# Cross-attention, then layer-normed self-attention with top-two expert values and outputs

A Trainium2 kernel in raw Bass, and a series of changes to it. Each change is traced through the code, then its result is given.

The kernel handles 32 sequences of 56 tokens in 16 pairs, first with cross-attention over `ctx` and then with a second attention stage whose gates pick two of eight experts per head. In the second stage a full `iteration(i)` runs the front half of pair i, the back half of pair i - 1 and the normalisation and gates of pair i + 1; the first two and last two calls are unrolled around a `Fori` loop. The tensor engine writes scores, values and outputs into hand-assigned banks of `ps`, ScalarE evacuates and exponentiates, and VectorE does the normalisation, expert choice, masks and corrections. GPSIMD prepares constants and zeroed padding. Order between engines comes from explicit semaphores, most of whose awaited counts grow with the iteration index.

## The inputs

The reference program's inputs, by name, type and shape:

~~~text
x: float32 [32, 56, 128]
ctx_1024: float32 [32, 1500, 128]
L0_xattn_Wq: float32 [128, 128]
L0_xattn_bq: float32 [128]
L0_xattn_Wk: float32 [128, 128]
L0_xattn_bk: float32 [128]
L0_xattn_Wv: float32 [128, 128]
L0_xattn_bv: float32 [128]
L0_ffn_Wq: float32 [16, 64, 128]
L0_ffn_Wk: float32 [16, 64, 128]
L0_ffn_Wv: float32 [8, 64, 128]
L0_ffn_Ws: float32 [16, 8, 128]
L0_ffn_Wd: float32 [16, 8, 128]
L0_ffn_Wo: float32 [8, 128, 64]
~~~

## The kernel

This version passes the check below. Parts that the changes do not touch are left out, as marked.

~~~python
from contextlib import ExitStack
import concourse.bass as bass
from concourse import mybir
F32 = mybir.dt.float32
F16 = mybir.dt.float16
BF16 = mybir.dt.bfloat16
ALU = mybir.AluOpType
ACT = mybir.ActivationFunctionType
AX = mybir.AxisListType
P = 128
BANK = 512
def xattn_ffn(
    nc: bass.Bass,
    x: bass.AP,
    ctx: bass.AP,
    wq: bass.AP,
    bq: bass.AP,
    wk: bass.AP,
    bk: bass.AP,
    wv: bass.AP,
    bv: bass.AP,
    fwq: bass.AP,
# ... lines 23 to 28 left out
):
    B, S, C = x.shape
    L = ctx.shape[1]
    H, DH, _ = fwq.shape
    E = fwv.shape[0]
    assert C == P and S == 56 and H == 16 and DH == 64 and E == 8
    NP = B // 2
    SLOT = 64
    HALF = S // 2
    TK = -(-L // P)
    RPP = L // P
    REST = L - RPP * P
    DUP = P - REST
    EPS = 1e-5
    SCALE = float(DH) ** -0.5
    HG = H // 4
    NQ = 4
    K16 = 2 * HG
    MIX_UP, PJ_UP = 4096.0, 16.0
# ... lines 48 to 50 left out
    with es:
        def sb(name, shape, dt=F32):
            return es.enter_context(nc.sbuf_tensor(name, shape, dt))
        def sem(name):
            return es.enter_context(nc.semaphore(name))
        ps = es.enter_context(nc.psum_tensor("ps", [P, 8, BANK], F32))
# ... lines 57 to 127 left out
        eq2 = sb("eq2", [P, 32, E], F16)
        r2 = sb("r2", [P, 32, E], F16)
        s2 = sb("s2", [P, 32], F16)
        oh2 = sb("oh2", [P, 32, E], F16)
        chosen = sb("chosen", [P, 2 * NQ * HG, E], F16)
        mix = sb("mix", [P, NQ, HG, E])
        mixp = sb("mixp", [P, 2, NQ * 2, H], F16)
        n_dv, n_dm, n_pj = NQ * 2 * HALF * H, NQ * HG * HALF * E // 2, NQ * 2 * DH
        assert n_dv + n_dm + n_pj <= 4 * TK * C
        dv = ctxf_all[:, 0:n_dv].bitcast(F16).rearrange("p (s k t h) -> p s k t h", s=2, k=NQ * 2, h=H)
        dm = ctxf_all[:, n_dv:n_dv + n_dm].bitcast(F16).rearrange("p (k r t j) -> p k r t j", k=NQ * HG, r=2, j=E // 2)
        pj = ctxf_all[:, n_dv + n_dm:n_dv + n_dm + n_pj].bitcast(F16).rearrange("p (s k d) -> p s k d", s=2, d=DH)
        smx = sb("smx", [P, 2 * K16])
        ssub = sb("ssub", [P, 2 * K16, S])
        e_sb = sb("e_sb", [P, K16, 2, SLOT])
        rs = sb("rs", [P, K16 * 2])
        rinv = sb("rinv", [P, K16 * 2])
        eT = sb("eT", [P, K16, P])
        vT = sb("vT", [P, H // 2, 2, SLOT])
        v_sb = sb("v_sb", [P, H, DH])
        attnf = sb("attnf", [P, 2 * K16, DH])
        ah = sb("ah", [P, 2 * K16, 2, DH], F16)
        aT = sb("aT", [P, E // 2, 2, SLOT])
        d_x = sem("d_x")
        d_w = sem("d_w")
        d_fw = sem("d_fw")
# ... lines 154 to 210 left out
        f_xnTe = sem("f_xnTe")
        f_g = sem("f_g")
        f_ge = sem("f_ge")
        f_th = sem("f_th")
        f_pj = sem("f_pj")
        f_pje = sem("f_pje")
        f_z1 = sem("f_z1")
        f_z2 = sem("f_z2")
        f_z1e = sem("f_z1e")
        f_z2e = sem("f_z2e")
        f_s = sem("f_s")
        f_mx = sem("f_mx")
        f_sub = sem("f_sub")
        f_e = sem("f_e")
        f_rs = sem("f_rs")
        f_ri = sem("f_ri")
        f_top = sem("f_top")
        f_mo = sem("f_mo")
        f_sg = sem("f_sg")
        f_mix = sem("f_mix")
        f_tr = sem("f_tr")
        f_tre = sem("f_tre")
        f_d = sem("f_d")
        f_pjl = sem("f_pjl")
        f_ml = sem("f_ml")
        f_dm = sem("f_dm")
        f_et = sem("f_et")
        f_ete = sem("f_ete")
        f_vt = sem("f_vt")
        f_vte = sem("f_vte")
        f_vv = sem("f_vv")
        f_vve = sem("f_vve")
# ... lines 243 to 251 left out
        def after(eng, s, value):
            if not isinstance(value, int) or value > 0:
                eng.wait_ge(s, value)
        NW, NFW = 6, 7
        NG = 4
        GW = B * S // NG
# ... lines 258 to 267 left out
            def load(k, n):
                sp.dma_start(ctxf[k][:, 0:RPP * C], ctx[n, 0:RPP * P, :].rearrange("(p r) c -> p (r c)", r=RPP)).then_inc(d_ctx[k], 16)
                sp.dma_start(ctxf[k][0:REST, RPP * C:], ctx[n, RPP * P:L, :]).then_inc(d_ctx[k], 16)
                sp.dma_start(ctxf[k][REST:P, RPP * C:], ctx[n, L - DUP:L, :]).then_inc(d_ctx[k], 16)
# ... lines 272 to 283 left out
            def loads(i):
                for k in range(4):
                    n = 4 * i + k
                    after(sp, nathi, n - 3)
                    after(sp, natlo, n - 3)
                    after(sp, natlo2, n - 3)
                    sp_load(k, n)
            def sp_load(k, n):
                flat = ctx.rearrange("n l c -> (n l) c")
                sp.dma_start(ctxf[k][:, 0:RPP * C],
                             flat[bass.ds(n * L, RPP * P), :].rearrange("(p r) c -> p (r c)", r=RPP)).then_inc(d_ctx[k], 16)
                sp.dma_start(ctxf[k][0:REST, RPP * C:], flat[bass.ds(n * L + RPP * P, REST), :]).then_inc(d_ctx[k], 16)
                sp.dma_start(ctxf[k][REST:P, RPP * C:], flat[bass.ds(n * L + L - DUP, DUP), :]).then_inc(d_ctx[k], 16)
# ... lines 297 to 305 left out
        def _(pool):
            pool.memset(x_all[:, :], 0.0).then_inc(c_zero, 1)
            pool.memset(ident[:, :], 0.0).then_inc(c_id, 1)
            pool.wait_ge(c_id, 1)
            pool.affine_select(out=ident[:, :], in_=ident[:, :], compare_op=ALU.not_equal, fill=1.0, base=0,
                               pattern=[[-1, P]], channel_multiplier=1).then_inc(c_id, 1)
            pool.memset(qT[:, :, :], 0.0).then_inc(c_zero, 1)
            pool.memset(tmax[:, :, :], 0.0).then_inc(c_zero, 1)
# ... lines 314 to 322 left out
            for e in range(E):
                pool.memset(rank[:, :, e], float(E - e)).then_inc(c_zero, 1)
            pool.memset(e_sb[:, :, :, :], 0.0).then_inc(c_zero, 1)
            pool.memset(vT[:, :, :, :], 0.0).then_inc(c_zero, 1)
            pool.memset(aT[:, :, :, :], 0.0).then_inc(c_zero, 1)
            pool.memset(xnT[:, :], 0.0).then_inc(c_zero, 1)
            def low_rows(n, k):
                after(pool, nathi, n + 1)
                pool.tensor_tensor(nat[k][:, 1, 7 * C:], ctxf[k][:, 7 * C:], nat[k][:, 0, 7 * C:], ALU.subtract).then_inc(natlo2, 1)
            def low_probs(n, b, pair):
                after(pool, expd, 2 * n + 2)
                after(pool, dend, pair)
                pool.tensor_tensor(p16[:, 1, :, b, 0:S], pf[b][:, :, :], p16[:, 0, :, b, 0:S], ALU.subtract).then_inc(plo, 1)
            def keep(pair):
                after(pool, x2d, pair + 1)
                pool.tensor_copy(x2_all[:, bass.ds(pair * C, C)], x2_cur[:, :]).then_inc(x2c, 1)
            def queries(pair, s):
                after(pool, st_done, 2 * pair - 2)
                pool.tensor_copy(qk_cur[s][:, :, :], qk_all[:, :, bass.ds(pair * (2 * S), 2 * S)]).then_inc(qkc, 1)
# ... lines 342 to 357 left out
            pool.tensor_tensor(x2_all[:, :].rearrange("p (n c) -> p n c", c=C), y_all[:, :].rearrange("p (n c) -> p n c", c=C),
                               bkq[:, 0:C].unsqueeze(1).broadcast_to((P, NP, C)), ALU.mult).then_inc(xbk, 1)
            low_rows(0, 0)
            low_rows(1, 1)
# ... lines 362 to 369 left out
        def _(act):
# ... lines 371 to 388 left out
            def split_hi(n, k, turn):
                act.wait_ge(d_ctx[k], 48 * (turn + 1))
                after(act, pvd, n - 3)
                act.copy(nat[k][:, 0, :], ctxf[k][:, :]).then_inc(nathi, 1)
            def t_evac(n, b):
                after(act, tfull, 3 * n + 2)
                after(act, st_done, n - 1)
                act.copy(ctxT[b][:, 8 * P:16 * P], ps[:, (3 * b + 1) % 2, :].bitcast(F16)).then_inc(tev_a, 1)
            def exps(n, b, pair):
                after(act, shd, n + 1)
                after(act, dend, pair)
                act.activation(p16[:, 0, :, b, 0:S].rearrange("p (a t) q -> p a t q", a=2),
                               ps[:, 2 + 2 * b:4 + 2 * b, 0:6 * S].rearrange("p a (t q) -> p a t q", t=6), ACT.Exp).then_inc(expd, 1)
                act.activation(pf[b][:, :, :].rearrange("p (a t) q -> p a (t q)", a=2),
                               ps[:, 2 + 2 * b:4 + 2 * b, 0:6 * S], ACT.Exp).then_inc(expd, 1)
            def steps(i):
                for s in range(2):
# ... lines 406 to 425 left out
            act.wait_ge(fp_pe, 1)
            act.mul(fwvT[:, :, :], ps[:, 0, :].rearrange("p (e d) -> p e d", e=E), PJ_UP).then_inc(fp_act, 1)
            act.wait_ge(fp_pe, 2)
            for g in range(2):
# ... lines 430 to 441 left out
            act.sqrt(st_std[:, :], st_ve[:, :]).then_inc(l2b, 1)
            def xnT_evac(i):
                after(act, f_xnT, i + 1)
                after(act, f_s, i)
                act.copy(xnT[:, 0:2 * S].rearrange("p (b t) -> p b t", b=2),
                         ps[:, 5, 0:P].rearrange("p (b t) -> p b t", b=2)[:, :, 0:S]).then_inc(f_xnTe, 1)
                act.copy(xn16[:, 0, :].rearrange("p (b t) -> p b t", b=2),
                         ps[:, 5, 0:P].rearrange("p (b t) -> p b t", b=2)[:, :, 0:S]).then_inc(f_xh, 1)
            def gates_out(i):
                after(act, f_g, i + 1)
                after(act, f_top, i)
                act.copy(g_sb[:, :, :].rearrange("p (g q n) e -> p q g (n e)", g=2, q=NQ),
                         ps[:, 2, 0:2 * P].rearrange("p (q g m) -> p q g m", q=NQ, g=2)).then_inc(f_ge, 1)
                act.wait_ge(f_ge, i + 1)
                after(act, f_sg, i)
                act.activation(th[:, :, :], g_sb[:, 0:16, :], ACT.Tanh, scale=0.5).then_inc(f_th, 1)
            def iteration(i, front=True, back=True, nxt=True):
                if back:
                    after(act, f_vt, i)
                    after(act, f_vv, i - 1)
                    act.mul(vT[:, :, :, 0:S].rearrange("p h b t -> p b t h"),
                            ps[:, 6:8, 0:8 * S].rearrange("p b (t h) -> p b t h", h=8), 1.0 / (MIX_UP * PJ_UP)).then_inc(f_vte, 1)
                if front:
                    after(act, f_pj, i + 1)
                    after(act, f_vt, i)
                    after(act, f_pjl, i)
                    act.copy(pj[:, 0, :, :], ps[:, 3, :].rearrange("p (q d) -> p q d", d=DH)).then_inc(f_pje, 1)
                    after(act, f_z1, i + 1)
                    after(act, f_s, i)
                    act.mul(z[:, 0:8, :].rearrange("p (a k) n -> p a (k n)", a=2), ps[:, 0:2, 0:8 * S], SCALE).then_inc(f_z1e, 1)
                    after(act, f_tr, i + 1)
                    after(act, f_d, i)
                    act.copy(mixp[:, 0, :, :], ps[:, 2, 0:P].rearrange("p (q h) -> p q h", h=H)).then_inc(f_tre, 1)
                if back:
                    after(act, f_vv, i)
                    after(act, f_pv, i - 1)
                    act.copy(v_sb[:, :, :].rearrange("p (a h) d -> p a (h d)", a=2), ps[:, 4:6, :]).then_inc(f_vve, 1)
                if front:
                    after(act, f_z2, i + 1)
                    after(act, f_s, i)
                    act.mul(z[:, 8:16, :].rearrange("p (a k) n -> p a (k n)", a=2), ps[:, 2:4, 0:8 * S], SCALE).then_inc(f_z2e, 1)
                if back:
                    after(act, f_a, i - 1)
                    for b in range(2):
                        k = slice(K16 * b, K16 * b + K16)
                        after(act, f_nrm, 2 * i - 1 + b)
                        act.copy(ah[:, k, 0, :], attnf[:, k, :]).then_inc(f_ahi, 1)
                if nxt:
                    xnT_evac(i + 1)
                if back:
                    after(act, f_a, i)
                    after(act, f_o, i - 1)
                    act.copy(aT[:, :, :, 0:S],
                             ps[:, 4, 0:8 * S].rearrange("p (b t j) -> p j b t", b=2, j=E // 2)).then_inc(f_ae, 1)
                if front:
                    after(act, f_sub, i + 1)
                    after(act, f_et, i)
                    after(act, f_rs, i)
                    act.activation(e_sb[:, :, :, 0:S].rearrange("p k b j -> p b k j"),
                                   ssub[:, :, :].rearrange("p (b k) j -> p b k j", b=2), ACT.Exp).then_inc(f_e, 1)
                if nxt:
                    gates_out(i + 1)
                if front:
                    after(act, f_et, i + 1)
                    after(act, f_pv, i)
                    act.copy(eT[:, :, :].rearrange("p (a k) n -> p a (k n)", a=2), ps[:, 0:2, :]).then_inc(f_ete, 1)
            act.wait_ge(c_zero, 22)
            xnT_evac(0)
            gates_out(0)
            iteration(0, back=False)
            iteration(1)
            with act.Fori(2, NP - 1) as i:
                iteration(i)
            iteration(NP - 1, nxt=False)
            iteration(NP, front=False, nxt=False)
        @block.vector
        def _(dve):
            v3 = lambda t: t[:, :].rearrange("p (n c) -> p n c", c=C)
            dve.wait_ge(c_id, 2)
            dve.tensor_copy(ident16[:, :], ident[:, :]).then_inc(c_dve, 1)
            for b in range(2):
                dve.tensor_copy(diag_q[SLOT * b:SLOT * b + SLOT, :], ident[SLOT * b:SLOT * b + SLOT, SLOT * b:SLOT * b + S]).then_inc(c_dve, 1)
            dve.wait_ge(d_w, 16 * NW)
            dve.tensor_copy(bk_rep[:, :], bk_col[:, 0:1].broadcast_to((P, C))).then_inc(c_bk, 1)
            dve.wait_ge(d_x, 32)
            def ln_stats(g):
                for n in range(4 * g, 4 * g + 4):
                    last = dve.bn_stats(bst_all[:, n, :], x_all[:, C * n:C * n + C])
                last.then_inc(ln_bn, 1)
                dve.wait_ge(ln_bn, g + 1)
                for n in range(4 * g, 4 * g + 4):
                    last = dve.bn_aggr(mv_all[:, 2 * n:2 * n + 2], bst_all[:, n, :])
                last.then_inc(ln_mv, 1)
                dve.wait_ge(ln_mv, g + 1)
                dve.tensor_scalar(st_ve[:, 4 * g:4 * g + 4], mv_all[:, :].rearrange("p (n k) -> p n k", k=2)[:, 4 * g:4 * g + 4, 1],
                                  EPS, None, ALU.add).then_inc(ln_var, 1)
            def ln_apply(g):
                dve.wait_ge(ln_sqrt, g + 1)
                dve.reciprocal(st_rstd[:, 4 * g:4 * g + 4], st_std[:, 4 * g:4 * g + 4]).then_inc(ln_rstd, 1)
                dve.wait_ge(ln_rstd, g + 1)
                for n in range(4 * g, 4 * g + 4):
                    last = dve.tensor_scalar(y_all[:, C * n:C * n + C], x_all[:, C * n:C * n + C], mv_all[:, 2 * n:2 * n + 1],
                                             st_rstd[:, n:n + 1], ALU.subtract, ALU.mult)
                last.then_inc(ln_x, 1)
# ... lines 546 to 552 left out
            dve.wait_ge(ln_x, NG)
            dve.tensor_tensor(v3(x_all), v3(x_all), bv_all[:, :].unsqueeze(1).broadcast_to((P, NP, C)), ALU.add).then_inc(c_xbv, 1)
            for q in range(4):
                r = slice(32 * q, 32 * q + 32)
                cut = ident[r, 32 * q:32 * q + HALF].unsqueeze(2)
                dve.tensor_copy(diag_h[r, :, :], cut.broadcast_to((32, HALF, H))).then_inc(c_dve, 1)
                dve.tensor_copy(diag_e[r, :, :], cut.broadcast_to((32, HALF, E // 2))).then_inc(c_dve, 1)
            for g in range(NG):
                dve.wait_ge(su_act, 2 + 2 * NG + g)
                dve.tensor_tensor(qk_all[:, 1, GW * g:GW * (g + 1)], ps[:, (5, 6, 7, 0)[g], 0:GW],
                                  qk_all[:, 0, GW * g:GW * (g + 1)], ALU.subtract).then_inc(su_dve, 1)
            def split_lo(n, k):
                after(dve, nathi, n + 1)
                dve.tensor_tensor(nat[k][:, 1, 0:7 * C], ctxf[k][:, 0:7 * C], nat[k][:, 0, 0:7 * C],
                                  ALU.subtract).then_inc(natlo, 1)
            def t_evac(n, b, c):
                after(dve, tfull, 3 * n + c + 1)
                after(dve, st_done, n - 1)
                dve.tensor_copy(ctxT[b][:, 8 * P * c:8 * P * (c + 1)], ps[:, (3 * b + c) % 2, :].bitcast(F16)).then_inc(tev_d, 1)
            def tile_max(n, pair, b):
                after(dve, st_done, n + 1)
                after(dve, tmT, pair)
                dve.tensor_reduce(tmax[:, b, 0:S], ps[:, 2 + 2 * b:4 + 2 * b, 0:6 * S].rearrange("p a (t q) -> p q a t", t=6),
                                  AX.XY, ALU.max).then_inc(tmx, 1)
            def shifts(pair):
                after(dve, tmT, pair + 1)
                dve.tensor_reduce(m_q[:, :], ps[:, 7, 0:P], AX.X, ALU.max).then_inc(mred, 1)
                dve.wait_ge(mred, pair + 1)
                dve.scalar_tensor_tensor(nshift[:, :], m_q[:, :], cq[:, bass.ds(pair, 1)], cq[:, bass.ds(pair, 1)],
                                         op0=ALU.add, op1=ALU.subtract).then_inc(nsh, 1)
                dve.wait_ge(nsh, pair + 1)
                after(dve, shd, 2 * pair)
                dve.tensor_scalar(dg[:, 0, :], diag_q[:, :], nshift[:, 0:1], None, ALU.mult).then_inc(dghi, 1)
                dve.wait_ge(dghi, pair + 1)
                dve.scalar_tensor_tensor(dg[:, 1, :], diag_q[:, :], nshift[:, 0:1], dg[:, 0, :],
                                         op0=ALU.mult, op1=ALU.subtract).then_inc(dgr, 1)
            def sums_out(pair):
                after(dve, pvd, 2 * pair + 2)
                after(dve, dend, pair + 1)
                after(dve, prj, pair)
                dve.tensor_copy(aoT[:, :, 0:S], ps[:, 6, 0:P].rearrange("p (b q) -> p b q", b=2)[:, :, 0:S]).then_inc(aor, 1)
            def den_out(pair):
                dve.reciprocal(rden[:, :], ps[:, 6, P:P + 1]).then_inc(rdn, 1)
            def result(pair):
                after(dve, rdn, pair + 1)
                after(dve, x2c, pair)
                after(dve, prj, pair + 1)
                dve.scalar_tensor_tensor(x2_cur[:, :], ps[:, 6, 2 * P:3 * P], rden[:, 0:1],
                                         x_all[:, bass.ds(pair * C, C)], op0=ALU.mult, op1=ALU.add).then_inc(x2d, 1)
            def moments(pair):
                dve.wait_ge(x2d, pair + 1)
                dve.bn_stats(bst[:, :], x2_cur[:, :]).then_inc(bsd, 1)
                dve.wait_ge(c_zero, 6)
                dve.wait_ge(bsd, pair + 1)
                dve.bn_aggr(mv_cur[:, :], bst[:, :]).then_inc(mvc, 1)
                dve.wait_ge(mvc, pair + 1)
                dve.tensor_copy(mv_all[:, bass.ds(pair * 2, 2)], mv_cur[:, :]).then_inc(mvd, 1)
# ... lines 610 to 640 left out
            dve.wait_ge(xbk, 1)
            dve.tensor_reduce(cq_x[:, :], v3(x2_all), AX.X, ALU.add).then_inc(cq_r, 1)
            dve.wait_ge(cq_r, 1)
            dve.tensor_scalar(cq[:, :], cq_x[:, :], bkq[:, C:C + 1], None, ALU.add).then_inc(su_dve, 1)
            dve.wait_ge(c_zero, 6)
            dve.wait_ge(c_xbv, 1)
# ... lines 647 to 662 left out
            dve.wait_ge(mvd, NP)
            dve.tensor_scalar(st_ve[:, :], mv_all[:, :].rearrange("p (n k) -> p n k", k=2)[:, :, 1], EPS, None, ALU.add).then_inc(l2a, 1)
            dve.wait_ge(l2b, 1)
            dve.reciprocal(st_rstd[:, :], st_std[:, :]).then_inc(l2c, 1)
            dve.wait_ge(l2c, 1)
            def normalise(i):
                after(dve, f_xnT, i)
                dve.tensor_scalar(xn[:, :], x2_all[:, bass.ds(i * C, C)], mv_all[:, bass.ds(i * 2, 1)],
                                  st_rstd[:, bass.ds(i, 1)], ALU.subtract, ALU.mult).then_inc(f_xn, 1)
            per8 = lambda t: t[:, :].unsqueeze(2).broadcast_to((P, 32, E))
            def top_two(i):
                after(dve, f_ge, i + 1)
                dve.tensor_reduce(m1[:, :], g_sb[:, :, :], AX.X, ALU.max).then_inc(t_[0], 1)
                dve.wait_ge(t_[0], i + 1)
                dve.tensor_tensor(eq1[:, :, :], g_sb[:, :, :], per8(m1), ALU.is_equal).then_inc(t_[1], 1)
                dve.wait_ge(t_[1], i + 1)
                dve.tensor_tensor(r1[:, :, :], eq1[:, :, :], rank[:, :, :], ALU.mult).then_inc(t_[2], 1)
                dve.wait_ge(t_[2], i + 1)
                dve.tensor_reduce(s1[:, :], r1[:, :, :], AX.X, ALU.max).then_inc(t_[3], 1)
                dve.wait_ge(t_[3], i + 1)
                dve.tensor_tensor(oh1[:, :, :], r1[:, :, :], per8(s1), ALU.is_equal).then_inc(t_[4], 1)
                dve.wait_ge(t_[4], i + 1)
                dve.scalar_tensor_tensor(g2[:, :, :], oh1[:, :, :], -3.0e38, g_sb[:, :, :], op0=ALU.mult, op1=ALU.add).then_inc(f_top, 1)
            def second(i):
                dve.wait_ge(f_top, i + 1)
                dve.tensor_reduce(m2[:, :], g2[:, :, :], AX.X, ALU.max).then_inc(t_[5], 1)
                dve.wait_ge(t_[5], i + 1)
                dve.tensor_tensor(eq2[:, :, :], g2[:, :, :], per8(m2), ALU.is_equal).then_inc(t_[6], 1)
                dve.wait_ge(t_[6], i + 1)
                dve.tensor_tensor(r2[:, :, :], eq2[:, :, :], rank[:, :, :], ALU.mult).then_inc(t_[7], 1)
                dve.wait_ge(t_[7], i + 1)
                dve.tensor_reduce(s2[:, :], r2[:, :, :], AX.X, ALU.max).then_inc(t_[8], 1)
                dve.wait_ge(t_[8], i + 1)
                dve.tensor_tensor(oh2[:, :, :], r2[:, :, :], per8(s2), ALU.is_equal).then_inc(t_[9], 1)
                dve.wait_ge(t_[9], i + 1)
                after(dve, f_dm, i)
                dve.tensor_tensor(chosen[:, :, :], oh1[:, :, :], oh2[:, :, :], ALU.add).then_inc(f_mo, 1)
            def mixing(i):
                after(dve, f_th, i + 1)
                dve.tensor_scalar(sg[:, :, :], th[:, :, :], 0.5 * MIX_UP, 0.5 * MIX_UP, ALU.mult, ALU.add).then_inc(f_sg, 1)
                dve.wait_ge(f_sg, i + 1)
                dve.wait_ge(f_mo, i + 1)
                after(dve, f_tr, i)
                dve.tensor_tensor(mix[:, :, :, :].rearrange("p q n e -> p (q n) e"), sg[:, :, :], chosen[:, 0:NQ * HG, :],
                                  ALU.mult).then_inc(f_mix, 1)
            def low_tokens(i):
                after(dve, f_xh, i + 1)
                after(dve, f_s, i)
                dve.tensor_tensor(xn16[:, 1, :].rearrange("p (b t) -> p b t", b=2),
                                  ps[:, 5, 0:P].rearrange("p (b t) -> p b t", b=2)[:, :, 0:S],
                                  xn16[:, 0, :].rearrange("p (b t) -> p b t", b=2), ALU.subtract).then_inc(f_xl, 1)
            def masks(i):
                dve.wait_ge(f_mo, i + 1)
                after(dve, f_a, i)
                dve.tensor_tensor(dm[:, :, :, :, :].rearrange("p k r t j -> p (k r) t j"),
                                  chosen[:, NQ * HG:, :].rearrange("p k (r j) -> p (k r) j", r=2).unsqueeze(2).broadcast_to((P, 2 * NQ * HG, HALF, E // 2)),
                                  diag_e[:, :, :].unsqueeze(1).broadcast_to((P, 2 * NQ * HG, HALF, E // 2)), ALU.mult).then_inc(f_dm, 1)
            def iteration(i, front=True, back=True, nxt=True):
                if front:
                    mixing(i)
                    after(dve, f_pje, i + 1)
                    after(dve, f_vt, i)
                    dve.tensor_tensor(pj[:, 1, :, :], ps[:, 3, :].rearrange("p (q d) -> p q d", d=DH), pj[:, 0, :, :],
                                      ALU.subtract).then_inc(f_pjl, 1)
                if nxt:
                    normalise(i + 1)
                if back:
                    after(dve, f_e, i)
                    dve.tensor_reduce(rs[:, :], e_sb[:, :, :, 0:S].rearrange("p k b j -> p (k b) j"), AX.X, ALU.add).then_inc(f_rs, 1)
                    dve.wait_ge(f_rs, i)
                    dve.reciprocal(rinv[:, :], rs[:, :]).then_inc(f_ri, 1)
                if front:
                    after(dve, f_tre, i + 1)
                    after(dve, f_vt, i)
                    dve.tensor_tensor(mixp[:, 1, :, :], ps[:, 2, 0:P].rearrange("p (q h) -> p q h", h=H), mixp[:, 0, :, :],
                                      ALU.subtract).then_inc(f_ml, 1)
                    for part in range(2):
                        if part == 1:
                            dve.wait_ge(f_ml, i + 1)
                        last = dve.tensor_tensor(dv[:, part, :, :, :],
                                                 mixp[:, part, :, :].unsqueeze(2).broadcast_to((P, 2 * NQ, HALF, H)),
                                                 diag_h[:, :, :].unsqueeze(1).broadcast_to((P, 2 * NQ, HALF, H)), ALU.mult)
                    last.then_inc(f_d, 1)
                if back:
                    after(dve, f_ri, i)
                    after(dve, f_pv, i)
                    for b in range(2):
                        k = slice(K16 * b, K16 * b + K16)
                        dve.tensor_tensor(attnf[:, k, :], ps[:, 6 + b, :].rearrange("p (k d) -> p k d", d=DH),
                                          rinv[:, :].rearrange("p (k b) -> p b k", b=2)[:, b, :].unsqueeze(2).broadcast_to((P, K16, DH)),
                                          ALU.mult).then_inc(f_nrm, 1)
                    after(dve, f_a, i - 1)
                    for b in range(2):
                        k = slice(K16 * b, K16 * b + K16)
                        dve.wait_ge(f_nrm, 2 * i - 1 + b)
                        dve.wait_ge(f_ahi, 2 * i - 1 + b)
                        dve.tensor_tensor(ah[:, k, 1, :], attnf[:, k, :], ah[:, k, 0, :], ALU.subtract).then_inc(f_alo, 1)
                if front:
                    after(dve, f_s, i + 1)
                    dve.tensor_reduce(smx[:, :], ps[:, 0:2, 0:8 * S].rearrange("p b (k j) -> p b k j", j=S), AX.X, ALU.max).then_inc(f_mx, 1)
                    dve.wait_ge(f_mx, i + 1)
                    after(dve, f_e, i)
                    dve.tensor_tensor(ssub[:, :, :].rearrange("p (b k) j -> p b k j", b=2),
                                      ps[:, 0:2, 0:8 * S].rearrange("p b (k j) -> p b k j", j=S),
                                      smx[:, :].rearrange("p (b k) -> p b k", b=2).unsqueeze(3).broadcast_to((P, 2, K16, S)),
                                      ALU.subtract).then_inc(f_sub, 1)
                if nxt:
                    low_tokens(i + 1)
                if front:
                    masks(i)
                if nxt:
                    top_two(i + 1)
                if back:
                    after(dve, f_o, i)
                    dve.tensor_tensor(y_all[:, bass.ds((i - 1) * C, C)], ps[:, 3, 0:C], x2_all[:, bass.ds((i - 1) * C, C)],
                                      ALU.add).then_inc(f_y, 1)
                if nxt:
                    second(i + 1)
            dve.wait_ge(c_zero, 22)
# ... lines 782 to 793 left out
        def _(pe):
            pe.wait_ge(c_id, 2)
            pe.wait_ge(d_w, 16 * NW)
            pe.transpose(ps[:, 0, 0:P], wq_nat[:, :], ident[:, :])
# ... lines 798 to 850 left out
            def max_turn(pair):
                after(pe, tmx, 2 * pair + 2)
                after(pe, mred, pair)
                pe.transpose(ps[:, 7, 0:P], tmax[:, :, :].rearrange("p b q -> p (b q)"), ident[:, :]).then_inc(tmT, 1)
            def shift(n, pair, b):
                after(pe, dgr, pair + 1)
                for a in range(2):
                    o = ps[:, 2 + 2 * b + a, 0:6 * S].rearrange("p (t q) -> p t q", t=6)
                    for part in range(2):
                        last = pe.matmul(o, rows_of[:, b, :],
                                         dg[:, part, :].unsqueeze(1).broadcast_to((P, 6, S)),
                                         start=False, stop=(part == 1), skip_group_check=True)
                last.then_inc(shd, 1)
# ... lines 864 to 876 left out
            def denominator(pair):
                for part in range(2):
                    for t in range(TK):
                        r = slice(0, P if t < TK - 1 else REST)
                        last = pe.matmul(ps[:, 6, P:P + 1], p16[r, part, t, :, :].rearrange("p b q -> p (b q)"), ones16[r, :],
                                         start=(part == 0 and t == 0), stop=(part == 1 and t == TK - 1))
                last.then_inc(dend, 1)
            def project(pair):
                after(pe, aor, pair + 1)
                after(pe, rdn, pair + 1)
                pe.matmul(ps[:, 6, 2 * P:3 * P], aoT[:, :, :].rearrange("p b q -> p (b q)"), wvT[:, :], start=True, stop=True).then_inc(prj, 1)
# ... lines 888 to 933 left out
            def head_products(h2):
                for a in range(2):
                    for k in range(4):
                        last = pe.matmul(ps[:, 4 * h2 + a, P * k:P * k + P], fwk_nat[DH * h2:DH * h2 + DH, 4 * a + k, :],
                                         fwq_nat[DH * h2:DH * h2 + DH, 4 * a + k, :], start=True, stop=True)
                last.then_inc(fp_pe, 1)
            values(2 * NP - 2, NP - 1, 0, 2)
            pe.wait_ge(fp_act, 2)
            head_products(0)
            values(2 * NP - 1, NP - 1, 1, 3)
            denominator(NP - 1)
            project(NP - 1)
            pe.wait_ge(expd, 4 * NP)
            head_products(1)
            def xn_turn(i):
                after(pe, f_xn, i + 1)
                after(pe, f_vve, i - 1)
                pe.transpose(ps[:, 5, 0:P], xn[:, :], ident[:, :]).then_inc(f_xnT, 1)
            def z_heads(h0, first_bank):
                for h in range(h0, h0 + 8):
                    k = h - h0
                    o = ps[:, first_bank + k // 4, 2 * S * (k % 4):2 * S * (k % 4) + 2 * S]
                    pe.matmul(o, mT[:, 0, h, :], xn16[:, 0, :], start=True, stop=False)
                    pe.matmul(o, mT[:, 0, h, :], xn16[:, 1, :], start=False, stop=False)
                    last = pe.matmul(o, mT[:, 1, h, :], xn16[:, 0, :], start=False, stop=True)
                return last
            def gates(i):
                after(pe, f_xnTe, i + 1)
                after(pe, f_z2e, i)
                for q in range(NQ):
                    for h4 in range(4):
                        last = pe.matmul(ps[32 * h4:32 * h4 + 32, 2, 64 * q:64 * q + 64], xnT[:, HALF * q:HALF * q + 32],
                                         wg[:, h4, :, :, :].rearrange("p g n e -> p (g n e)"), start=True, stop=True)
                last.then_inc(f_g, 1)
            def iteration(i, front=True, back=True, nxt=True):
# ... lines 969 to 981 left out
                if front:
# ... lines 983 to 1000 left out
                    last.then_inc(f_tr, 1)
                if back:
                    after(pe, f_vte, i)
                    after(pe, f_ae, i - 1)
                    for k in range(8):
                        last = pe.transpose(ps[:, 4 + k // 4, P * (k % 4):P * (k % 4) + P],
                                            vT[:, k, :, :].rearrange("p b t -> p (b t)"), ident[:, :])
                    last.then_inc(f_vv, 1)
                if front:
                    after(pe, f_pje, i + 1)
                    after(pe, f_pjl, i + 1)
                    after(pe, f_tre, i + 1)
                    after(pe, f_ml, i + 1)
                    z_heads(8, 2).then_inc(f_z2, 1)
                if back:
                    pe.wait_ge(c_id, 2)
                    after(pe, f_ete, i)
                    after(pe, f_vve, i)
                    for half in range(2):
                        for hg in range(HG):
                            for h4 in range(4):
                                for b in range(2):
                                    r = slice(SLOT * b, SLOT * b + SLOT)
                                    last = pe.matmul(ps[32 * h4:32 * h4 + 32, 6 + b, 256 * half + 64 * hg:256 * half + 64 * hg + 64],
                                                     eT[r, HG * half + hg, 32 * h4:32 * h4 + 32],
                                                     v_sb[r, 4 * hg + h4, :], start=True, stop=True)
                    last.then_inc(f_pv, 1)
                if front:
                    after(pe, f_z1e, i + 1)
                    after(pe, f_z2e, i + 1)
                    for q in range(NQ):
                        b = q // 2
                        for h4 in range(4):
                            last = pe.matmul(ps[32 * h4:32 * h4 + 32, b, 224 * (q % 2):224 * (q % 2) + 224].rearrange("p (n j) -> p n j", j=S),
                                             xnT[:, HALF * q:HALF * q + 32], z[:, h4::4, S * b:S * b + S], start=True, stop=True)
                    last.then_inc(f_s, 1)
                if nxt:
                    xn_turn(i + 1)
                if back:
                    after(pe, f_dm, i)
                    for q in range(NQ):
                        if q % 2 == 0:
                            after(pe, f_alo, 2 * i - 1 + q // 2)
                        for hg in range(HG):
                            n = HG * q + hg
                            for a in range(2):
                                for r in range(2):
                                    last = pe.matmul(ps[DH * r:DH * r + DH, 4, 2 * S * q:2 * S * q + 2 * S], ah[:, n, a, :],
                                                     dm[:, n, r, :, :].rearrange("p t j -> p (t j)"),
                                                     start=(hg + a == 0), stop=(hg == HG - 1 and a == 1))
                    last.then_inc(f_a, 1)
                if nxt:
                    gates(i + 1)
                if back:
                    after(pe, f_ae, i)
                    if front:
                        after(pe, f_z2e, i + 1)
                    for j in range(E // 2):
                        last = pe.matmul(ps[:, 3, 0:C], aT[:, j, :, :].rearrange("p b t -> p (b t)"), wo2[:, j, :],
                                         start=(j == 0), stop=(j == E // 2 - 1))
                    last.then_inc(f_o, 1)
                if front:
                    after(pe, f_e, i + 1)
                    after(pe, f_sub, i + 1)
                    for k in range(K16):
                        last = pe.transpose(ps[:, k // 4, P * (k % 4):P * (k % 4) + P],
                                            e_sb[:, k, :, :].rearrange("p b j -> p (b j)"), ident[:, :])
                    last.then_inc(f_et, 1)
            pe.wait_ge(mvd, NP)
            pe.wait_ge(fp_act, 5)
            pe.wait_ge(fp_dve, 2)
            xn_turn(0)
            gates(0)
            iteration(0, back=False)
            iteration(1)
            with pe.Fori(2, NP - 1) as i:
                iteration(i)
            iteration(NP - 1, nxt=False)
            iteration(NP, front=False, nxt=False)
_INS = ['x', 'ctx_1024', 'L0_xattn_Wq', 'L0_xattn_bq', 'L0_xattn_Wk', 'L0_xattn_bk', 'L0_xattn_Wv', 'L0_xattn_bv',
        'L0_ffn_Wq', 'L0_ffn_Wk', 'L0_ffn_Wv', 'L0_ffn_Ws', 'L0_ffn_Wd', 'L0_ffn_Wo']
_OUTS = [((32, 56, 128), 'float32')]
def kernel(**inputs):
# ... lines 1084 to 1089 left out
    for name in _INS:
        a = _np.ascontiguousarray(inputs[name])
        arrays[f"in_{name}_dram"] = a
        args.append(nc.dram_tensor(f"in_{name}_dram", a.shape, _mybir.dt.from_np(a.dtype), kind="ExternalInput").ap())
    for i, (shape, dtype) in enumerate(_OUTS):
        dt = _mybir.dt.from_np(_np.dtype(dtype))
        args.append(nc.dram_tensor(f"out_{i}_dram", shape, dt, kind="ExternalOutput").ap())
# ... lines 1097 to 1100 left out
~~~

## The check

Each version is built for the chip and then run in the instruction-level simulator with its race detector on. The run must end, and the outputs must be finite and agree with the reference within bounds. A version can fail by a data race (a PSUM bank conflict among them), a semaphore race, a deadlock, NaN or inf, wrong values, a read of memory that it has not written, or a refusal by the build. The simulator fills memory that was never written with NaN and refuses most reads of bytes that still belong to an earlier tile.

## Change 1, to the kernel above

~~~diff
--- before.py
+++ after.py
@@ -137,8 +137,7 @@
         dv = ctxf_all[:, 0:n_dv].bitcast(F16).rearrange("p (s k t h) -> p s k t h", s=2, k=NQ * 2, h=H)
         dm = ctxf_all[:, n_dv:n_dv + n_dm].bitcast(F16).rearrange("p (k r t j) -> p k r t j", k=NQ * HG, r=2, j=E // 2)
         pj = ctxf_all[:, n_dv + n_dm:n_dv + n_dm + n_pj].bitcast(F16).rearrange("p (s k d) -> p s k d", s=2, d=DH)
-        smx = sb("smx", [P, 2 * K16])
-        ssub = sb("ssub", [P, 2 * K16, S])
+        smn = sb("smn", [P, 2 * K16])
         e_sb = sb("e_sb", [P, K16, 2, SLOT])
         rs = sb("rs", [P, K16 * 2])
         rinv = sb("rinv", [P, K16 * 2])
@@ -220,9 +219,7 @@
         f_z2e = sem("f_z2e")
         f_s = sem("f_s")
         f_mx = sem("f_mx")
-        f_sub = sem("f_sub")
         f_e = sem("f_e")
-        f_rs = sem("f_rs")
         f_ri = sem("f_ri")
         f_top = sem("f_top")
         f_mo = sem("f_mo")
@@ -455,12 +452,22 @@
                 act.wait_ge(f_ge, i + 1)
                 after(act, f_sg, i)
                 act.activation(th[:, :, :], g_sb[:, 0:16, :], ACT.Tanh, scale=0.5).then_inc(f_th, 1)
+            def exps(i, b):
+                if b == 0:
+                    after(act, f_mx, i + 1)
+                    after(act, f_et, i)
+                    after(act, f_ri, i)
+                for k in range(K16):
+                    last = act.activation(e_sb[:, k, b, 0:S], ps[:, b, S * k:S * k + S], ACT.Exp,
+                                          bias=smn[:, K16 * b + k:K16 * b + k + 1], scale=-1.0,
+                                          accum_out=rs[:, 2 * k + b:2 * k + b + 1])
+                last.then_inc(f_e, 1)
             def iteration(i, front=True, back=True, nxt=True):
                 if back:
                     after(act, f_vt, i)
                     after(act, f_vv, i - 1)
-                    act.mul(vT[:, :, :, 0:S].rearrange("p h b t -> p b t h"),
-                            ps[:, 6:8, 0:8 * S].rearrange("p b (t h) -> p b t h", h=8), 1.0 / (MIX_UP * PJ_UP)).then_inc(f_vte, 1)
+                    act.mul(vT[:, :, :, 0:S], ps[:, 6:8, 0:8 * S].rearrange("p b (t h) -> p h b t", h=8),
+                            1.0 / (MIX_UP * PJ_UP)).then_inc(f_vte, 1)
                 if front:
                     after(act, f_pj, i + 1)
                     after(act, f_vt, i)
@@ -494,13 +501,7 @@
                     act.copy(aT[:, :, :, 0:S],
                              ps[:, 4, 0:8 * S].rearrange("p (b t j) -> p j b t", b=2, j=E // 2)).then_inc(f_ae, 1)
                 if front:
-                    after(act, f_sub, i + 1)
-                    after(act, f_et, i)
-                    after(act, f_rs, i)
-                    act.activation(e_sb[:, :, :, 0:S].rearrange("p k b j -> p b k j"),
-                                   ssub[:, :, :].rearrange("p (b k) j -> p b k j", b=2), ACT.Exp).then_inc(f_e, 1)
-                if nxt:
-                    gates_out(i + 1)
+                    exps(i, 1)
                 if front:
                     after(act, f_et, i + 1)
                     after(act, f_pv, i)
@@ -727,9 +728,7 @@
                 if nxt:
                     normalise(i + 1)
                 if back:
-                    after(dve, f_e, i)
-                    dve.tensor_reduce(rs[:, :], e_sb[:, :, :, 0:S].rearrange("p k b j -> p (k b) j"), AX.X, ALU.add).then_inc(f_rs, 1)
-                    dve.wait_ge(f_rs, i)
+                    after(dve, f_e, 2 * i)
                     dve.reciprocal(rinv[:, :], rs[:, :]).then_inc(f_ri, 1)
                 if front:
                     after(dve, f_tre, i + 1)
@@ -751,21 +750,17 @@
                         dve.tensor_tensor(attnf[:, k, :], ps[:, 6 + b, :].rearrange("p (k d) -> p k d", d=DH),
                                           rinv[:, :].rearrange("p (k b) -> p b k", b=2)[:, b, :].unsqueeze(2).broadcast_to((P, K16, DH)),
                                           ALU.mult).then_inc(f_nrm, 1)
+                if front:
+                    after(dve, f_s, i + 1)
+                    after(dve, f_e, 2 * i)
+                    dve.tensor_reduce(smn[:, :], ps[:, 0:2, 0:8 * S].rearrange("p b (k j) -> p b k j", j=S), AX.X, ALU.min).then_inc(f_mx, 1)
+                if back:
                     after(dve, f_a, i - 1)
                     for b in range(2):
                         k = slice(K16 * b, K16 * b + K16)
                         dve.wait_ge(f_nrm, 2 * i - 1 + b)
                         dve.wait_ge(f_ahi, 2 * i - 1 + b)
                         dve.tensor_tensor(ah[:, k, 1, :], attnf[:, k, :], ah[:, k, 0, :], ALU.subtract).then_inc(f_alo, 1)
-                if front:
-                    after(dve, f_s, i + 1)
-                    dve.tensor_reduce(smx[:, :], ps[:, 0:2, 0:8 * S].rearrange("p b (k j) -> p b k j", j=S), AX.X, ALU.max).then_inc(f_mx, 1)
-                    dve.wait_ge(f_mx, i + 1)
-                    after(dve, f_e, i)
-                    dve.tensor_tensor(ssub[:, :, :].rearrange("p (b k) j -> p b k j", b=2),
-                                      ps[:, 0:2, 0:8 * S].rearrange("p b (k j) -> p b k j", j=S),
-                                      smx[:, :].rearrange("p (b k) -> p b k", b=2).unsqueeze(3).broadcast_to((P, 2, K16, S)),
-                                      ALU.subtract).then_inc(f_sub, 1)
                 if nxt:
                     low_tokens(i + 1)
                 if front:
@@ -1036,6 +1031,7 @@
                     last.then_inc(f_s, 1)
                 if nxt:
                     xn_turn(i + 1)
+                    gates(i + 1)
                 if back:
                     after(pe, f_dm, i)
                     for q in range(NQ):
@@ -1049,8 +1045,6 @@
                                                      dm[:, n, r, :, :].rearrange("p t j -> p (t j)"),
                                                      start=(hg + a == 0), stop=(hg == HG - 1 and a == 1))
                     last.then_inc(f_a, 1)
-                if nxt:
-                    gates(i + 1)
                 if back:
                     after(pe, f_ae, i)
                     if front:
@@ -1060,8 +1054,7 @@
                                          start=(j == 0), stop=(j == E // 2 - 1))
                     last.then_inc(f_o, 1)
                 if front:
-                    after(pe, f_e, i + 1)
-                    after(pe, f_sub, i + 1)
+                    after(pe, f_e, 2 * i + 2)
                     for k in range(K16):
                         last = pe.transpose(ps[:, k // 4, P * (k % 4):P * (k % 4) + P],
                                             e_sb[:, k, :, :].rearrange("p b j -> p (b j)"), ident[:, :])
~~~

The change replaces `smx`, `ssub` and the separate sum with a minimum in `smn` and `ACT.Exp` calls in `exps` that accumulate into `rs`, and moves `gates(i + 1)` earlier. Two things are to be checked: whether the ScalarE `iteration` raises `f_e` and `f_ge` to every count waited for, and whether `scale=-1.0` with bias `smn` yields the softmax of the scores in `ps`.

`exps` raises `f_e` once per call and `iteration` calls only `exps(i, 1)`, so iteration 0 leaves `f_e` at 1 while `after(pe, f_e, 2 * i + 2)` asks for 2. With `gates_out(i + 1)` removed, `f_ge` stays at 1 while `top_two(1)` asks for 2. Both counts fall short, yet neither stands ahead of `exps(0, 1)` on ScalarE, so that call is met first.

Its waits, `f_mx` included, sit under `if b == 0`, so `exps(0, 1)` has none. Its bias is `smn` columns 8 to 15, whose only writer is VectorE's `tensor_reduce`. Once `f_s` is 1 that reduce costs 120 + 896 cycles at 0.96 GHz by the Trainium skill's VectorE page. ScalarE follows one transpose with two copies of 172 + 112 cycles at 1.2 GHz, and gets there sooner. The first `ACT.Exp` reads `smn` before anything wrote it.

The formula is wrong too: `z` keeps `SCALE`, so exp(min - s) is the softmax of the negated scores. That would show only in finished outputs.

Verdict: it reads memory that it has not written, or goes out of bounds.

Result: the version read memory that it had not written, or went out of bounds.

~~~text
RuntimeError: Attempt to read data for sbuf tensor smn (id: 88) accessed memory that's uninitialized
~~~

## Change 2, to the kernel above

~~~diff
--- before.py
+++ after.py
@@ -947,7 +947,7 @@
             head_products(1)
             def xn_turn(i):
                 after(pe, f_xn, i + 1)
-                after(pe, f_vve, i - 1)
+                after(pe, f_vve, i)
                 pe.transpose(ps[:, 5, 0:P], xn[:, :], ident[:, :]).then_inc(f_xnT, 1)
             def z_heads(h0, first_bank):
                 for h in range(h0, h0 + 8):
@@ -1013,9 +1013,9 @@
                     after(pe, f_ml, i + 1)
                     z_heads(8, 2).then_inc(f_z2, 1)
                 if back:
-                    pe.wait_ge(c_id, 2)
                     after(pe, f_ete, i)
                     after(pe, f_vve, i)
+                    pe.wait_ge(c_id, 2)
                     for half in range(2):
                         for hg in range(HG):
                             for h4 in range(4):
~~~

The change raises the `f_vve` count that `xn_turn` waits for by one and moves the wait on `c_id` behind those on `f_ete` and `f_vve`. Two things are to be checked: whether `f_vve` can reach the count that `xn_turn(i + 1)` needs while the tensor engine stands there, and whether the `eT` by `v_sb` matmuls keep every wait they need in the new order.

`after` emits no wait for an integer count of 0, so `xn_turn(0)` has no wait on `f_vve` and brings `f_xnT` to 1. Inside the tensor engine's `iteration(0, back=False)`, `xn_turn(1)` now asks for `f_vve` at 1. The increment belongs to the `v_sb` copy, which stands under `if back`, so ScalarE first issues it in `iteration(1)`.

Before that copy, ScalarE must pass `xnT_evac(1)` in its own iteration 0, and there `after(act, f_xnT, i + 1)` asks for 2. The second increment of `f_xnT` is the transpose inside `xn_turn(1)`. So the transpose waits for the copy, the copy stands behind ScalarE's wait, and that wait needs the transpose. VectorE joins at `low_tokens(1)`, needing `f_xh` at 2 from the same `xnT_evac(1)`. All three stop.

For the matmuls, the waits on `f_ete`, `f_vve` and `c_id` all still precede the first one. Their mutual order removes nothing, and `c_id` already reached 2 at the block's start. The circle closes in iteration 0, before these matmuls.

Verdict: it deadlocks.

Result: the version deadlocked.

~~~text
DeadlockException: Deadlock detected!
simulate(): machine quiescent with 7 timeline(s) still parked — deadlock:
  Core 0: ACT waits for PE, PE waits for ACT.
  The program has branches, so an instruction said to be still to come may never run.
  Core 0: ACT is stuck at I-664 (EventSemaphore, just before kernel.py:446): f_xnT (Sem162) is 1 and must be >= 2. PE I-3457 (Matmult, kernel.py:951) would add 1, but PE is stuck at it; 2 more instructions would add to it.
  Core 0: PE is stuck at I-3457 (Matmult, kernel.py:951): f_vve (Sem194) is 0 and must be >= 1. ACT I-690 (TensorCopy, kernel.py:478) would add 1, but comes 16 instructions after I-664, where ACT is stuck; 3 more instructions would add to it.
[cut]
~~~

## Change 3, to the kernel above

~~~diff
--- before.py
+++ after.py
@@ -459,8 +459,8 @@
                 if back:
                     after(act, f_vt, i)
                     after(act, f_vv, i - 1)
-                    act.mul(vT[:, :, :, 0:S].rearrange("p h b t -> p b t h"),
-                            ps[:, 6:8, 0:8 * S].rearrange("p b (t h) -> p b t h", h=8), 1.0 / (MIX_UP * PJ_UP)).then_inc(f_vte, 1)
+                    act.mul(vT[:, :, :, 0:S], ps[:, 6:8, 0:8 * S].rearrange("p b (t h) -> p h b t", h=8),
+                            1.0 / (MIX_UP * PJ_UP)).then_inc(f_vte, 1)
                 if front:
                     after(act, f_pj, i + 1)
                     after(act, f_vt, i)
~~~

The change reorders the dimensions of the ScalarE `act.mul` that fills `vT`, so that both operands are walked as `p h b t` instead of `p b t h`. Two things are to be checked: whether each element of `ps` banks 6 and 7 still lands at its own head, batch and token in `vT`, and whether `f_vte` still covers the whole write before the transposes read `vT`.

`vT` is `[P, 8, 2, 64]`, and the new output `vT[:, :, :, 0:S]` walks head, batch, token with steps 128, 64 and 1. The input pattern `p b (t h) -> p h b t` with `h=8` walks the same three indices with steps 1, 512 and 8. Element (h, b, t) therefore comes from bank 6 + b, column 8t + h, and goes to `vT[p, h, b, t]`. The former order paired exactly these addresses, over the same 8 * 2 * 56 = 896 elements per partition. Each side still has the partition dimension plus three, all fp32.

The copy remains one ScalarE instruction, and `f_vte` is attached to it; the Trainium skill's PSUM page states that engine-attached updates fire on completion. It runs once per back half, so pair i - 1 raises `f_vte` to i. The tensor engine's `after(pe, f_vte, i)` precedes the eight transposes, so they see every column. Padding columns 56 to 63 are outside both patterns and keep GPSIMD's zeros. Reuse of `vT` is held by `after(act, f_vv, i - 1)`, unchanged.

Verdict: it passes the check.

Result: the version passed the check.

## Change 4, to the kernel above

~~~diff
--- before.py
+++ after.py
@@ -1013,7 +1013,6 @@
                     after(pe, f_ml, i + 1)
                     z_heads(8, 2).then_inc(f_z2, 1)
                 if back:
-                    pe.wait_ge(c_id, 2)
                     after(pe, f_ete, i)
                     after(pe, f_vve, i)
                     for half in range(2):
~~~

The change removes the tensor engine's wait on `c_id` ahead of the `eT` by `v_sb` matmuls in `iteration`. Two things are to be checked: whether the wait on `c_id` at the start of the tensor engine's block already covers every later use of `ident`, and whether the waits that remain order the writes of `eT` and `v_sb` and the earlier reads of `ps` banks 6 and 7 before these matmuls.

GPSIMD raises `c_id` twice, on the `memset` of `ident` and on the `affine_select` that completes it. The tensor engine's block opens with `pe.wait_ge(c_id, 2)`, ahead of its first transpose, so every later instruction on that queue already stands behind the finished `ident`. The matmuls below the deleted line read `eT` and `v_sb` and do not touch `ident`.

For those operands the surviving waits count correctly. ScalarE's `eT` copy in iteration i - 1 brings `f_ete` to i, and its `v_sb` copy in iteration i brings `f_vve` to i; both are awaited before the first matmul.

Banks 6 and 7 were read by the `vT` multiply, covered by `after(pe, f_vte, i)` earlier in the iteration. They were also read by VectorE's `attnf` products of iteration i - 1. There the tensor engine awaited `f_alo` up to 2(i - 1), and each `f_alo` follows a wait on the matching `f_nrm`. By the Trainium skill's TensorE page, matmuls start and complete in program order, so the new writes follow both reads.

Verdict: it passes the check.

Result: the version passed the check.
